# A change to a kernel

A Trainium2 kernel in Tile. Each change is traced through the code before it is run; then its result is given, and at the end why.

## The inputs

From the reference program:

~~~python
kernel_name = 'mk_sandwich_d1_jaxref_r2_a9e720'
_drawn_inputs = setup_inputs
def setup_inputs(seed: int=0):
    np.random.seed(seed)
    _w = jnp.asarray
    def _L0_attn_setup():
        import jax, jax.numpy as jnp
        import numpy as np
        H = 16
        W = 128
        NEG = -1000000000.0
        key = jax.random.key(seed)
        k1, k2 = jax.random.split(key)
        x = jax.random.normal(k1, (4, 2048, 512), dtype=jnp.float32)
        w_qkv = jax.random.normal(k2, (512, 1536), dtype=jnp.float32) * 0.02
        return {'x': x, 'w_qkv': w_qkv}
    _L0_attn_in = _L0_attn_setup()
    def _L0_ffn_setup():
        import jax, jax.numpy as jnp
        import numpy as np
        B, S, H, F, E = (8, 1024, 512, 2048, 8)
        INIT_LAMBDA = 0.2
        key = jax.random.key(seed)
        ks = jax.random.split(key, 12)
        std = 0.02
        return {'hidden_states': jax.random.normal(ks[0], (B, S, H), jnp.float32), 'gate_w1': jax.random.normal(ks[1], (H, H), jnp.float32) * 0.01, 'gate_b1': jnp.zeros((H,), jnp.float32), 'gate_w2': jax.random.normal(ks[2], (E, H), jnp.float32) * 0.01, 'gate_b2': jnp.full((E,), INIT_LAMBDA, jnp.float32), 'W1': jax.random.normal(ks[3], (F, H), jnp.float32) * std, 'b1': jax.random.normal(ks[4], (F,), jnp.float32) * std, 'W2': jax.random.normal(ks[5], (H, F), jnp.float32) * std, 'b2': jax.random.normal(ks[6], (H,), jnp.float32) * std, 'TW1': jax.random.normal(ks[7], (E, F, H), jnp.float32) * std, 'Tb1': jax.random.normal(ks[8], (E, F), jnp.float32) * std, 'TW2': jax.random.normal(ks[9], (E, H, F), jnp.float32) * std, 'Tb2': jax.random.normal(ks[10], (E, H), jnp.float32) * std}
    _L0_ffn_in = _L0_ffn_setup()
    _d = {'L0_attn_x': _L0_attn_in['x'], 'L0_attn_w_qkv': _L0_attn_in['w_qkv'], 'L0_ffn_gate_w1': _L0_ffn_in['gate_w1'], 'L0_ffn_gate_b1': _L0_ffn_in['gate_b1'], 'L0_ffn_gate_w2': _L0_ffn_in['gate_w2'], 'L0_ffn_gate_b2': _L0_ffn_in['gate_b2'], 'L0_ffn_W1': _L0_ffn_in['W1'], 'L0_ffn_b1': _L0_ffn_in['b1'], 'L0_ffn_W2': _L0_ffn_in['W2'], 'L0_ffn_b2': _L0_ffn_in['b2'], 'L0_ffn_TW1': _L0_ffn_in['TW1'], 'L0_ffn_Tb1': _L0_ffn_in['Tb1'], 'L0_ffn_TW2': _L0_ffn_in['TW2'], 'L0_ffn_Tb2': _L0_ffn_in['Tb2']}
    _x0 = _d['L0_attn_x']
    _d['L0_attn_x'] = jax.random.normal(jax.random.fold_in(jax.random.key(seed), 1), (4, 2048, 512), dtype=_x0.dtype)
    del _x0
    return _d
def setup_inputs(seed=0):
    import zlib
    import numpy as np
    out = dict(_drawn_inputs(seed))
    spreads = {'L0_ffn_gate_b1': (0.0, 0.737), 'L0_ffn_gate_b2': (0.20000000298023224, 0.2)}
    factors = {'L0_ffn_gate_w1': 3.548, 'L0_ffn_Tb1': 4.153, 'L0_ffn_Tb2': 2.72}
    for name, (base, spread) in spreads.items():
        noise = np.random.default_rng([zlib.crc32(name.encode()), seed]).standard_normal(out[name].shape)
        drawn = base * np.exp(spread * noise) if base else spread * noise
        out[name] = jnp.asarray(drawn.astype(out[name].dtype))
    for name, factor in factors.items():
        out[name] = (out[name] * factor).astype(out[name].dtype)
    return out
~~~

## The kernel

This version passes the check below. Parts that the changes do not touch are left out, as marked.

~~~python
from contextlib import ExitStack
import concourse.bass as bass
import concourse.tile as tile
from concourse import mybir
from concourse.bass import ts
from concourse.masks import make_identity
from concourse._compat import with_exitstack
F32 = mybir.dt.float32
AF = mybir.ActivationFunctionType
ALU = mybir.AluOpType
AX = mybir.AxisListType
PSUM = bass.MemoryType.PSUM
DRAM = bass.MemoryType.DRAM
P = 128
NB, L, D = 4, 2048, 512
H, E = 16, 32
W = 128
NW = L // W
KC = D // P
TB = 512
WB = TB // W
NBLK = L // TB
FF = 2048
NX = 8
FC = FF // P
HX = NX // 2
# ... lines 27 to 29 left out
def sandwich(ctx: ExitStack, tc: tile.TileContext, x, w_qkv, gw1, gb1, gw2, gb2, w1, b1, w2, b2, tw1, tb1, tw2, tb2, out):
    nc = tc.nc
    ctx.enter_context(tc.manual_schedule())
    const = ctx.enter_context(tc.tile_pool(name="const", bufs=1))
    small = ctx.enter_context(tc.tile_pool(name="small", bufs=4))
    mix = ctx.enter_context(tc.tile_pool(name="mix", bufs=2))
    wp = ctx.enter_context(tc.tile_pool(name="wp", bufs=1))
    dram = ctx.enter_context(tc.tile_pool(name="dram", bufs=1, space=DRAM))
    NBK = NB * NBLK
    NWA = NB * NW
    NS = NWA * KC
    HC = FC // 2
    Q = D // 2
    ident = const.tile([P, P], F32, name="ident")
    ones = const.tile([1, P], F32, name="ones")
    mhalf = const.tile([P, 1], F32, name="mhalf")
    g_all = [const.tile([P, NX], F32, name=f"g{b}") for b in range(NB)]
    mb1_all = [const.tile([P, FC], F32, name=f"mb1_{b}") for b in range(NB)]
    gw1_sb = const.tile([P, KC, D], F32, name="gw1_sb")
    gw2_sb = const.tile([P, KC, NX], F32, name="gw2_sb")
    gb1_sb = const.tile([P, KC], F32, name="gb1_sb")
    gb2_row = const.tile([P, NX], F32, name="gb2_row")
    gb2_col = const.tile([NX, 1], F32, name="gb2_col")
    b1_sb = const.tile([P, FC], F32, name="b1_sb")
    tb1_sb = const.tile([P, NX, FC], F32, name="tb1_sb")
    b2_sb = const.tile([1, D], F32, name="b2_sb")
    tb2_sb = const.tile([NX, D], F32, name="tb2_sb")
    x1_d = {W_: dram.tile([P, D], F32, name=f"x1d_{W_}") for W_ in range(NWA)}
    xT_d = {K: dram.tile([P, KC, TB], F32, name=f"xTd_{K}") for K in range(NBK)}
    m1_d = {
        (b, c, i): dram.tile([P, 2, n, Q], F32, name=f"m1d_{b}_{c}_{i}")
        for b in range(NB)
# ... lines 62 to 68 stand in the diff
        st = small.tile([P, 6], F32, tag="st", name=f"st_{tag}")
        nc.vector.bn_stats(st, src)
        mv = small.tile([P, 2], F32, tag="mv", name=f"mv_{tag}")
        nc.vector.bn_aggr(mv, st)
        ve = small.tile([P, 1], F32, tag="ve", name=f"ve_{tag}")
        nc.gpsimd.tensor_scalar(ve, mv[:, 1:2], EPS, None, ALU.add)
        rs = small.tile([P, 1], F32, tag="rs", name=f"rs_{tag}")
        nc.gpsimd.tensor_tensor(rs, ve, mhalf, ALU.pow)
        return mv, rs
# ... lines 78 to 153 stand in the diff
                    lhsT=gw2_sb[:, kc, :],
                    rhs=hm[:, kc : kc + 1],
                    start=(kc == 0),
                    stop=(kc == KC - 1),
# ... lines 158 to 176 stand in the diff
    win = {}
    oT_last = const.tile([P, KC, P], F32, name="oT_last")
    hsum_of = {
        b: const.tile([P, KC, NBLK], F32, name=f"hsum_{b}") for b in range(NB)
    }
    def out_transposes(W_, pt):
        for g in range(KC):
            nc.tensor.transpose(pt[:, g, :], win[W_]["oT"][:, g, :], ident)
    def out_scaled(W_, pt):
        st = win[W_]
        rden = small.tile([P, H], F32, tag="rden", name=f"rden_{W_}")
        nc.vector.reciprocal(rden, st["den"])
        a = st["a"]
        nc.vector.tensor_tensor(
            a.rearrange("p (h e) -> p h e", e=E),
            pt.rearrange("p g (r e) -> p (g r) e", e=E),
            rden.unsqueeze(2).to_broadcast([P, H, E]),
            ALU.mult,
        )
        st["sb"] = stats(a, f"b{W_}")
    def residual(W_):
        st = win[W_]
        x1 = st["x1"]
        normalize(x1, st["a"], st["sb"])
        nc.vector.tensor_tensor(x1, x1, st["x"], ALU.add)
        nc.sync.dma_start(x1_d[W_], x1)
        st["sc"] = stats(x1, f"c{W_}")
    def normed(W_):
        st = win[W_]
        normalize(st["xn2"], st["x1"], st["sc"])
    def xn2_transposes(W_, pt):
        for kc in range(KC):
            nc.tensor.transpose(pt[:, kc, :], win[W_]["xn2"][:, ts(kc, P)], ident)
    def xn2_store(W_, pt):
        K, w = divmod(W_, WB)
        xo = win[W_]["xo"]
        nc.scalar.copy(xo, pt)
        nc.sync.dma_start(xT_d[K][:, :, ts(w, P)], xo)
        del win[W_]
    xT_of, tT_of, w1_of = {}, {}, {}
    def load_block(K):
        xT_of[K] = wp.tile([P, KC, TB], F32, tag="w0", name=f"fxT_{K}")
        nc.sync.dma_start(xT_of[K], xT_d[K])
    def quarters(K):
        xT = xT_of[K]
        return [xT[:, 2 * i : 2 * i + 2, j * Q : (j + 1) * Q] for i in range(2) for j in range(2)]
    def right_sums(K):
        b11, b12, b21, b22 = quarters(K)
        t = tT_of[K] = wp.tile([P, 4, 2, Q], F32, tag="w1", name=f"tT_{K}")
        nc.vector.tensor_tensor(t[:, 0], b12, b11, ALU.subtract)
        nc.vector.tensor_tensor(t[:, 2], b22, b12, ALU.subtract)
        nc.vector.tensor_tensor(t[:, 1], b22, t[:, 0], ALU.subtract)
        nc.vector.tensor_tensor(t[:, 3], b21, t[:, 1], ALU.subtract)
# ... lines 230 to 235 stand in the diff
        ps_s = actx.enter_context(tc.tile_pool(name="ps_s", bufs=2, space=PSUM))
        ps_t = actx.enter_context(tc.tile_pool(name="ps_t", bufs=2, space=PSUM))
        ps_o = actx.enter_context(tc.tile_pool(name="ps_o", bufs=1, space=PSUM))
        ps_m = actx.enter_context(tc.tile_pool(name="ps_m", bufs=1, space=PSUM))
        def load_tile(K, t, tag, bufs):
            b, k = divmod(K, NBLK)
            xt = qkvp.tile([P, D], F32, tag=tag, bufs=bufs, name=f"{tag}_{K}_{t}")
            nc.sync.dma_start(xt, x[b, k * TB + t * P : k * TB + (t + 1) * P])
            return xt
        x_of, xs_of, xn_of, xnT_of, q_of, k_of, v_of, gT_of = {}, {}, {}, {}, {}, {}, {}, {}
        for t in range(WB):
            x_of[0, t] = load_tile(0, t, "x", 4)
        wqkv = [wp.tile([P, KC, D], F32, tag=f"w{i}", name=f"wqkv_{i}") for i in range(3)]
        for i in range(3):
            nc.sync.dma_start(wqkv[i], w_qkv[:, ts(i, D)].rearrange("(k p) o -> p k o", p=P))
        make_identity(nc, ident)
        nc.gpsimd.memset(ones, 1.0)
        nc.gpsimd.memset(mhalf, -0.5)
        def load_rest():
            nc.sync.dma_start(gw1_sb, gw1.rearrange("(k p) o -> p k o", p=P))
            nc.sync.dma_start(gw2_sb, gw2.rearrange("(k p) e -> p k e", p=P))
            nc.sync.dma_start(gb1_sb, gb1)
            nc.sync.dma_start(gb2_row, gb2.rearrange("e o -> o e").to_broadcast([P, NX]))
            nc.sync.dma_start(gb2_col, gb2)
            nc.sync.dma_start(b1_sb, b1)
            nc.sync.dma_start(tb1_sb, tb1)
            nc.sync.dma_start(b2_sb, b2)
            nc.sync.dma_start(tb2_sb, tb2)
        def norm_stats(K, t):
            xs_of[K, t] = stats(x_of[K, t], f"a{K}_{t}")
        def norm_tile(K, t):
            xn = work.tile([P, D], F32, tag="xn", name=f"xn_{K}_{t}")
            normalize(xn, x_of.pop((K, t)), xs_of.pop((K, t)))
            xn_of[K, t] = xn
        def place_tile(K, t, evac):
            if t == 0:
                xnT_of[K] = qkvp.tile([P, KC, TB], F32, tag="xnT", bufs=2, name=f"xnT_{K}")
            pt = ps_t.tile([P, KC, P], F32, tag="pt", name=f"pt_a{K}_{t}")
            xn = xn_of.pop((K, t))
            for kc in range(KC):
                nc.tensor.transpose(pt[:, kc, :], xn[:, ts(kc, P)], ident)
            evac(xnT_of[K][:, :, ts(t, P)], pt)
        def project(K, i, m, pm):
            if m == 0:
                d, name = (q_of, k_of, v_of)[i], "qkv"[i]
                d[K] = qkvp.tile([P, KC, TB], F32, tag=name, name=f"{name}_{K}")
            xnT = xnT_of[K]
            for kc in range(KC):
                if i < 2:
                    l, r = wqkv[i][:, kc, ts(m, P)], xnT[:, kc, :]
                else:
                    l, r = xnT[:, kc, ts(m, P)], wqkv[2][:, kc, :]
                nc.tensor.matmul(pm, lhsT=l, rhs=r, start=(kc == 0), stop=(kc == KC - 1))
        def projected(K, i, m, pm):
            if i == 0:
                nc.scalar.mul(q_of[K][:, m, :], pm, QSCALE)
            elif i == 1:
                nc.vector.tensor_copy(k_of[K][:, m, :], pm)
            else:
                nc.scalar.copy(v_of[K][:, m, :], pm)
        def span_of(W_):
            b, w = divmod(W_, NW)
            lo, hi = max(w - 1, 0), min(w + 1, NW - 1)
            return b * NW + lo, hi - lo + 1
        def open_window(W_):
            win[W_] = {
                "nm": small.tile([P, H], F32, tag="nm", name=f"nm_{W_}"),
                "den": small.tile([P, H], F32, tag="den", name=f"den_{W_}"),
                "pr": {},
                "prT": {},
            }
            if W_ == NWA - 1:
                win[W_]["oT"] = oT_last
                return
            win[W_] |= {
                "a": work.tile([P, D], F32, tag="a", name=f"a_{W_}"),
                "x1": work.tile([P, D], F32, tag="x1", name=f"x1_{W_}"),
                "xn2": work.tile([P, D], F32, tag="xn2", name=f"xn2_{W_}"),
                "oT": work.tile([P, KC, P], F32, tag="oT", name=f"oT_{W_}"),
                "xo": work.tile([P, KC, P], F32, tag="xo", name=f"xo_{W_}"),
                "x": load_tile(W_ // WB, W_ % WB, "xr", 3),
            }
        def scores(i):
            W_, g = divmod(i, KC)
# ... lines 320 to 322 left out
            st = win[W_]
            q = q_of[W_ // WB]
            runs = []
            for kb in sorted({j // WB for j in range(lo, lo + nk)}):
                js = [j for j in range(lo, lo + nk) if j // WB == kb]
                runs.append((kb, js[0] % WB, len(js), (js[0] - lo) * W))
            scs = [ps_s.tile([P, 2, TB], F32, tag="sc", name=f"sc_{i}_{u}") for u in range(2)]
            for r in range(4):
                rows = slice(r * E, (r + 1) * E)
                for kb, j0, nj, col in runs:
                    nc.tensor.matmul(
                        scs[r // 2][:, r % 2, col : col + nj * W],
                        lhsT=q[rows, g, ts(W_ % WB, W)],
                        rhs=k_of[kb][rows, g, j0 * W : (j0 + nj) * W],
# ... lines 337 to 339 left out
            for u in range(2):
                h = g * 4 + u * 2
                nc.vector.tensor_reduce(
                    st["nm"][:, h : h + 2], scs[u][:, :, : nk * W], AX.X, ALU.max, negate=True
                )
            st["sc", g] = scs
        def exponentials(i):
            W_, g = divmod(i, KC)
            nk = span_of(W_)[1]
            st = win[W_]
            scs = st.pop(("sc", g))
            for r in range(4):
                h = g * 4 + r
                pr = work.tile([P, 3 * W], F32, tag="pr", bufs=8, name=f"pr_{i}_{r}")
                nc.scalar.activation(
                    pr[:, : nk * W],
                    scs[r // 2][:, r % 2, : nk * W],
                    AF.Exp,
                    bias=st["nm"][:, h : h + 1],
                    accum_out=st["den"][:, h : h + 1],
                )
                st["pr"][h] = pr
        def turn(i, j):
            W_, g = divmod(i, KC)
            st = win[W_]
            pt = ps_t.tile([P, 4, W], F32, tag="pt", name=f"ptp_{i}_{j}")
# ... lines 366 to 375 stand in the diff
            lo, nk = span_of(W_)
            st = win[W_]
            if g == 0:
                st["po"] = ps_o.tile([P, KC, P], F32, tag="po", name=f"po_{W_}")
            for j in range(nk):
                kb, jj = divmod(lo + j, WB)
                prT = st["prT"].pop((g, j))
                for r in range(4):
                    h = g * 4 + r
                    nc.tensor.matmul(
                        st["po"][r * E : (r + 1) * E, g, :],
                        lhsT=v_of[kb][:, jj, h * E : (h + 1) * E],
                        rhs=prT[:, r, :],
                        start=(j == 0),
                        stop=(j == nk - 1),
                    )
            if g == KC - 1:
                nc.scalar.copy(st["oT"], st.pop("po"))
        slots = range(-16, NS + 64)
        dense = {i: None for i in slots}
        aux = {i: [] for i in slots}
        rest = {i: [] for i in slots}
        first = {i: [] for i in slots}
        for K in range(1, NBK):
            s0 = 4 * (4 * K - 5)
            if K > 1:
                for t in range(WB):
                    first[s0 + t - 6].append(lambda K=K, t=t: x_of.__setitem__((K, t), load_tile(K, t, "x", 4)))
                    rest[s0 + t - 3].append(lambda K=K, t=t: norm_stats(K, t))
                    rest[s0 + t - 2].append(lambda K=K, t=t: norm_tile(K, t))
                    aux[s0 + t].append(lambda K=K, t=t: place_tile(K, t, nc.vector.tensor_copy))
            for n, i in enumerate((0, 1, 2)):
                for m in range(KC):
                    dense[s0 + 4 + 4 * n + m] = (
# ... lines 410 to 429 stand in the diff
            fill(W_, pt)
            use(W_, pt)
        for W_ in range(NWA - 1):
            aux[4 * W_ + 4].append(lambda W_=W_: via_pt(out_transposes, out_scaled, W_, "pto"))
            rest[4 * W_ + 5].append(lambda W_=W_: residual(W_))
            rest[4 * W_ + 6].append(lambda W_=W_: normed(W_))
            aux[4 * W_ + 7].append(lambda W_=W_: via_pt(xn2_transposes, xn2_store, W_, "ptx"))
        first[240].append(lambda: load_first(0, 0, 0, wp, "w2"))
        first[240].append(lambda: load_block(0))
        rest[243].append(lambda: right_sums(0))
        for t in range(WB):
            norm_stats(0, t)
        for t in range(WB):
            norm_tile(0, t)
            place_tile(0, t, nc.scalar.copy)
        for t in range(WB):
            x_of[1, t] = load_tile(1, t, "x", 4)
        load_rest()
        for n, (i, m) in enumerate((i, m) for i in range(3) for m in range(KC)):
            if n % 2 == 0:
                pair = ps_s.tile([P, 2, TB], F32, tag="sc", name=f"pm0_{n}")
            project(0, i, m, pair[:, n % 2, :])
            projected(0, i, m, pair[:, n % 2, :])
            if n in (2, 3, 4, 5):
                norm_stats(1, n - 2)
            if n in (5, 6, 7, 8):
                norm_tile(1, n - 5)
            if n in (8, 9, 10, 11):
# ... lines 458 to 464 stand in the diff
            for f in first[i]:
                f()
            if i + 1 < NS:
                scores(i + 1)
            turn(i, 0)
            turn(i, 1)
            if i + 1 < NS:
                exponentials(i + 1)
            if dense[i]:
                pm = ps_m.tile([P, TB], F32, tag="pm", name=f"pm_{i}")
                dense[i][0](pm)
            if nk == 3:
                turn(i, 2)
            if dense[i]:
                dense[i][1](pm)
            for f in aux[i][:1]:
                f()
            values(i)
            for f in aux[i][1:]:
# ... lines 484 to 505 stand in the diff
        def left(n, which):
            i, j = divmod(which, 4)
            return w1_of[sets[n][1], i][:, :, j]
        def product(bank, factor, right, start):
            for f in range(2):
                for kc in range(2):
                    nc.tensor.matmul(
                        bank[:, f, :],
                        lhsT=factor[:, f, kc * P : (kc + 1) * P],
                        rhs=right[:, kc, :],
                        start=(start and f == 0 and kc == 0),
                        stop=True,
                        skip_group_check=True,
                    )
        def gelu(K, c, u, half, src):
            for f in range(2):
                nc.scalar.activation(
                    u[:, f, half * Q : (half + 1) * Q],
                    src[:, f, :],
                    AF.Gelu_apprx_tanh,
                    bias=mb1_all[K // NBLK][:, c + f : c + f + 1],
                )
        def begin(n):
            K, c = sets[n]
            b11, b12, b21, b22 = quarters(K)
            for cc in (c, c + HC):
                us[cc] = wts.tile([P, 2, TB], F32, tag=f"u{cc}", name=f"u{cc}_{K}")
            S = {
                "u": us[c],
                "u_": us[c + HC],
                "X": ps_x.tile([P, 2, Q], F32, tag="x", name=f"px_{n}"),
                "Z": ps_x.tile([P, 2, Q], F32, tag="z", name=f"pz_{n}"),
            }
            for name in "av":
                S[name] = io.tile([P, 2, Q], F32, tag="cp", bufs=5, name=f"cp{name}_{n}")
            product(S["X"], left(n, A11), b11, True)
            nc.scalar.copy(S["a"], S["X"])
            product(S["Z"], left(n, S1), tT_of[K][:, 0], True)
            nc.scalar.copy(S["v"], S["Z"])
            return S
        def middle(n, S, before, step):
            K, c = sets[n]
            b11, b12, b21, b22 = quarters(K)
            t, X, Z = tT_of[K], S["X"], S["Z"]
            Y = ps_y.tile([P, 2, Q], F32, tag="y", bufs=1, name=f"py_{n}")
            product(Y, left(n, A12), b21, True)
            step()
            nc.vector.tensor_tensor(S["a"], Y, S["a"], ALU.add)
            product(X, left(n, S2), t[:, 1], False)
            S["b"] = io.tile([P, 2, Q], F32, tag="cp", bufs=5, name=f"cpb_{n}")
            nc.scalar.copy(S["b"], X)
            if before:
                end(*before)
            gelu(K, c, S["u"], 0, S["a"])
            product(Z, left(n, S4), b22, False)
            step()
            nc.vector.tensor_tensor(S["b"], Z, S["b"], ALU.add)
            product(X, left(n, S3), t[:, 2], False)
            step()
            nc.vector.tensor_tensor(S["v"], X, S["v"], ALU.add)
            step()
        def end(n, S):
            K, c = sets[n]
            product(S["X"], left(n, A22), tT_of[K][:, 3], False)
# ... lines 570 to 679 stand in the diff
    L0_attn_w_qkv,
    L0_ffn_gate_w1,
    L0_ffn_gate_b1,
    L0_ffn_gate_w2,
    L0_ffn_gate_b2,
    L0_ffn_W1,
    L0_ffn_b1,
    L0_ffn_W2,
    L0_ffn_b2,
    L0_ffn_TW1,
    L0_ffn_Tb1,
    L0_ffn_TW2,
    L0_ffn_Tb2,
):
    import numpy as np
    import concourse.bacc as bacc
    from concourse.bass_utils import run_bass_kernel_spmd
    a = np.asarray
    laid = {
        "x": a(L0_attn_x),
        "w_qkv": a(L0_attn_w_qkv),
        "gw1": a(L0_ffn_gate_w1).T,
        "gb1": a(L0_ffn_gate_b1).reshape(KC, P).T,
        "gw2": a(L0_ffn_gate_w2).T,
        "gb2": a(L0_ffn_gate_b2).reshape(NX, 1),
        "w1": a(L0_ffn_W1).reshape(FC, P, KC, P).transpose(0, 3, 2, 1).reshape(FC, P, D),
        "b1": a(L0_ffn_b1).reshape(FC, P).T,
        "w2": a(L0_ffn_W2).T.reshape(FC, P, D),
        "b2": a(L0_ffn_b2).reshape(1, D),
        "tw1": a(L0_ffn_TW1).reshape(NX, FC, P, KC, P).transpose(0, 1, 4, 3, 2).reshape(NX, FC, P, D),
        "tb1": a(L0_ffn_Tb1).reshape(NX, FC, P).transpose(2, 0, 1),
        "tw2": a(L0_ffn_TW2).transpose(0, 2, 1).reshape(NX, FC, P, D),
# ... lines 712 to 715 left out
    for name in _INS:
        arr = np.ascontiguousarray(laid[name])
        arrays[f"in_{name}"] = arr
        args.append(nc.dram_tensor(f"in_{name}", arr.shape, mybir.dt.from_np(arr.dtype), kind="ExternalInput").ap())
    args.append(nc.dram_tensor("out_0", (NB, L, D), F32, kind="ExternalOutput").ap())
# ... lines 721 to 724 left out
~~~

## The check

Each version is built for the chip and then run in the instruction-level simulator with its race detector on. The run must end, and the outputs must be finite and agree with the reference within bounds. A version can fail by a data race, a semaphore race, a deadlock, NaN or inf, wrong values, a read of memory that it has not written, or a refusal by the build. The simulator fills memory that was never written with NaN and refuses most reads of bytes that still belong to an earlier tile. Tile gives a tile its slot at its first write; tiles of one tag take their slots in the order in which the code first writes them, while other ready work may be reordered; a deadlock over slots is found when the kernel is built. The race detector takes semaphore waits and drains, with what follows from them, as order. Queue order serves between TensorE's matmuls and transposes, except in the row-tile case below; on another engine it does not order a compute instruction's write after an earlier compute instruction's read, whatever the distance. It also counts as data races, when nothing orders them, two engines on one PSUM bank and 32-partition quadrant, reads included; two matmuls from different row tiles of one tiling mode into one bank and quadrant; and two Pool instructions in which different Q7 cores both read or both write the same 16 partitions, the cores being counted from each operand's start partition. A wait on an engine's compute instruction covers its earlier compute instructions. Most reads of SBUF or PSUM bytes last written under another tensor's name are refused, padding included.

## Change 1, to the kernel above

~~~diff
--- before.py
+++ after.py
@@ -62,7 +62,7 @@
         for c in range(0, HC, 2)
         for i, n in enumerate((4, 3))
     }
-    m2_d = {(b, c): dram.tile([P, 2, D], F32, name=f"m2d_{b}_{c}") for b in range(NB) for c in range(HC)}
+    m2_d = {b: dram.tile([P, 7, HC, Q], F32, name=f"m2d_{b}") for b in range(NB)}
     mb2_d = {b: dram.tile([P, D], F32, name=f"mb2d_{b}") for b in range(NB)}
     A11, A12, S1, S2, S4, S3, A22 = range(7)
     def stats(src, tag):
@@ -78,76 +78,80 @@
     def normalize(dst, src, sm):
         mv, rs = sm
         nc.vector.tensor_scalar(dst, src, mv[:, 0:1], rs, ALU.subtract, ALU.mult)
-    def mixer(b):
-        todo = [(s, c, e) for s in range(2) for c in range(HC) for e in range(NX)]
+    def mixer():
+        todo = [(b, s, c, e) for b in range(NB) for s in range(2) for c in range(HC) for e in range(NX)]
         ets, accs = {}, {}
         late = []
         def halves(t):
             return t.rearrange("(h c) p d -> c p h d", h=2)
         def load(n):
-            s, c, e = todo[n]
+            b, s, c, e = todo[n]
             base, exps = ((w1, tw1), (w2, tw2))[s]
             if e == 0:
                 acc = mix.tile([P, 2, D], F32, tag="acc", name=f"acc_{b}_{s}_{c}")
                 nc.sync.dma_start(acc, halves(base)[c])
-                accs[s, c] = acc
+                accs[b, s, c] = acc
             et = mix.tile([P, 2, D], F32, tag="exps", bufs=4, name=f"exps_{b}_{s}_{c}_{e}")
             nc.sync.dma_start(et, halves(exps[e])[c])
             ets[n] = et
-        def store_first(c, acc, sums):
-            early, later = (m1_d[b, c - c % 2, i][:, c % 2] for i in range(2))
-            nc.sync.dma_start(early[:, A11 : A12 + 1, :], acc[:, 0, :].rearrange("p (q d) -> p q d", d=Q))
-            nc.sync.dma_start(early[:, S1 : S2 + 1, :], sums[:, 0:2, :])
-            nc.sync.dma_start(later[:, S4 - 4, :], sums[:, 2, :])
-            nc.sync.dma_start(later[:, S3 - 4 : A22 - 3, :], acc[:, 1, :].rearrange("p (q d) -> p q d", d=Q))
+        def store(b, s, c, acc, sums):
+            rows = acc.rearrange("p h (q d) -> p h q d", d=Q)
+            if s == 0:
+                early, later = (m1_d[b, c - c % 2, i][:, c % 2] for i in range(2))
+                nc.sync.dma_start(early[:, A11 : A12 + 1, :], rows[:, 0])
+                nc.sync.dma_start(early[:, S1 : S2 + 1, :], sums[:, 0:2, :])
+                nc.sync.dma_start(later[:, S4 - 4, :], sums[:, 2, :])
+                nc.sync.dma_start(later[:, S3 - 4 : A22 - 3, :], rows[:, 1])
+            else:
+                nc.sync.dma_start(m2_d[b][:, A11 : A12 + 1, c, :], rows[:, :, 0, :])
+                nc.sync.dma_start(m2_d[b][:, S1 : S4 + 1, c, :], sums)
+                nc.sync.dma_start(m2_d[b][:, S3 : A22 + 1, c, :], rows[:, :, 1, :])
         for n in range(3):
             load(n)
-        for n, (s, c, e) in enumerate(todo):
+        for n, (b, s, c, e) in enumerate(todo):
             if n + 3 < len(todo):
                 load(n + 3)
             for f in late:
                 f()
             late = []
-            acc = accs[s, c]
+            acc = accs[b, s, c]
             nc.vector.scalar_tensor_tensor(acc, ets.pop(n), g_all[b][:, e : e + 1], acc, ALU.mult, ALU.add)
+            yield
             if e == NX - 1:
-                del accs[s, c]
-                if s == 0:
-                    yield
-                    a11, a12, a21, a22 = (acc[:, i, j * Q : (j + 1) * Q] for i in range(2) for j in range(2))
-                    sums = mix.tile([P, 3, Q], F32, tag="sums", bufs=1, name=f"sums_{b}_{c}")
-                    nc.vector.tensor_tensor(sums[:, 0, :], a21, a22, ALU.add)
-                    nc.vector.tensor_tensor(a21, a11, a21, ALU.subtract)
-                    nc.vector.tensor_tensor(sums[:, 1, :], sums[:, 0, :], a11, ALU.subtract)
-                    nc.vector.tensor_tensor(sums[:, 2, :], a12, sums[:, 1, :], ALU.subtract)
-                    late.append(lambda c=c, acc=acc, sums=sums: store_first(c, acc, sums))
-                else:
-                    late.append(lambda c=c, acc=acc: nc.sync.dma_start(m2_d[b, c], acc))
-            yield
+                del accs[b, s, c]
+                q = [[acc[:, h, j * Q : (j + 1) * Q] for j in range(2)] for h in range(2)]
+                a11, a12, a21, a22 = (q[i][j] if s == 0 else q[j][i] for i in range(2) for j in range(2))
+                sums = mix.tile([P, 3, Q], F32, tag="sums", bufs=1, name=f"sums_{b}_{s}_{c}")
+                nc.vector.tensor_tensor(sums[:, 0, :], a21, a22, ALU.add)
+                nc.vector.tensor_tensor(a21, a11, a21, ALU.subtract)
+                nc.vector.tensor_tensor(sums[:, 1, :], sums[:, 0, :], a11, ALU.subtract)
+                nc.vector.tensor_tensor(sums[:, 2, :], a12, sums[:, 1, :], ALU.subtract)
+                late.append(lambda b=b, s=s, c=c, acc=acc, sums=sums: store(b, s, c, acc, sums))
+                yield
         for f in late:
             f()
     def gate_matmuls(pm, xT, oc):
         for kc in range(KC):
             nc.tensor.matmul(pm, lhsT=gw1_sb[:, kc, ts(oc, P)], rhs=xT[:, kc, :], start=(kc == 0), stop=(kc == KC - 1))
-    def gate_sum(pm, K, oc, hsum, pool):
-        hr = pool.tile([P, TB], F32, tag="r", name=f"hr_{K}_{oc}")
+    def gate_sum(pm, K, oc, hsum, spare):
+        hr = spare(f"hr_{K}_{oc}")
         k = K % NBLK
         nc.scalar.activation(hr, pm, AF.Relu, bias=gb1_sb[:, oc : oc + 1], accum_out=hsum[:, oc, k : k + 1])
-    def gate_end(b, hsum, pool, ps, tag):
+    def gate_end(b, hsum, spare, bank):
         hm = small.tile([P, KC], F32, tag="hm", name=f"hm_{b}")
         gc = small.tile([NX, 1], F32, tag="gc", name=f"gc_{b}")
-        hbs, gcbs = [], []
+        hbs = []
+        gcb = small.tile([NX, P], F32, tag="gcb", bufs=1, name=f"gcb_{b}")
         def means():
             nc.vector.tensor_reduce(hm, hsum, AX.X, ALU.add)
             nc.vector.tensor_scalar(hm, hm, 1.0 / L, None, ALU.mult)
+            hb = spare(f"hb_{b}").rearrange("p (k t) -> p k t", t=P)
+            nc.vector.tensor_copy(hb, hm.unsqueeze(2).to_broadcast([P, KC, P]))
+            hbs.append(hb)
+        def experts():
+            pg = bank(f"pg_{b}")
             for kc in range(KC):
-                hb = pool.tile([P, P], F32, tag="hb", bufs=4, name=f"hb_{b}_{kc}")
-                nc.vector.tensor_copy(hb, hm[:, kc : kc + 1].to_broadcast([P, P]))
-                hbs.append(hb)
-        def experts():
-            pg = ps.tile([P, D], F32, tag=tag, bufs=3 if tag == "py" else 1, name=f"pg_{b}")
-            for kc in range(KC):
-                nc.tensor.matmul(pg[:, :NX], lhsT=hbs[kc], rhs=gw2_sb[:, kc, :], start=(kc == 0), stop=(kc == KC - 1))
+                nc.tensor.matmul(pg[:, :NX], lhsT=hbs[0][:, kc, :], rhs=gw2_sb[:, kc, :], start=(kc == 0), stop=(kc == KC - 1))
             for kc in range(KC):
                 nc.tensor.matmul(
                     pg[:NX, NX : NX + 1],
@@ -158,19 +162,17 @@
                 )
             nc.vector.tensor_tensor(g_all[b], pg[:, :NX], gb2_row, ALU.add)
             nc.vector.tensor_tensor(gc, pg[:NX, NX : NX + 1], gb2_col, ALU.add)
-            gcb = pool.tile([NX, P], F32, tag="gcb", bufs=1, name=f"gcb_{b}")
             nc.vector.tensor_copy(gcb, gc.to_broadcast([NX, P]))
-            gcbs.append(gcb)
             mb1 = mb1_all[b]
             for e in range(NX):
                 nc.vector.scalar_tensor_tensor(
                     mb1, tb1_sb[:, e, :], g_all[b][:, e : e + 1], b1_sb if e == 0 else mb1, ALU.mult, ALU.add
                 )
         def biases():
-            pb = ps.tile([P, D], F32, tag=tag, bufs=3 if tag == "py" else 1, name=f"pb_{b}")
-            nc.tensor.matmul(pb, lhsT=gcbs[0], rhs=tb2_sb, start=True, stop=False)
+            pb = bank(f"pb_{b}")
+            nc.tensor.matmul(pb, lhsT=gcb, rhs=tb2_sb, start=True, stop=False)
             nc.tensor.matmul(pb, lhsT=ones, rhs=b2_sb, start=False, stop=True)
-            mb2 = pool.tile([P, D], F32, tag="r", name=f"mb2s_{b}")
+            mb2 = spare(f"mb2s_{b}")
             nc.scalar.copy(mb2, pb)
             nc.sync.dma_start(mb2_d[b], mb2)
         return means, experts, biases
@@ -230,6 +232,7 @@
     def load_first(b, c, i, pool, tag):
         w1_of[c, i] = pool.tile([P, 2, (4, 3)[i], Q], F32, tag=tag, name=f"w1_{c}_{i}_{b}")
         nc.sync.dma_start(w1_of[c, i], m1_d[b, c, i])
+    blend = mixer()
     with ExitStack() as actx:
         qkvp = actx.enter_context(tc.tile_pool(name="qkvp", bufs=2))
         work = actx.enter_context(tc.tile_pool(name="work", bufs=2))
@@ -366,10 +369,7 @@
             for r in range(4):
                 nc.tensor.transpose(pt[:, r, :], st["pr"][g * 4 + r][:, ts(j, W)], ident)
             prT = work.tile([P, 4, W], F32, tag="prT", bufs=4, name=f"prT_{i}_{j}")
-            if j == 0:
-                nc.vector.tensor_copy(prT, pt)
-            else:
-                nc.scalar.copy(prT, pt)
+            nc.scalar.copy(prT, pt)
             st["prT"][g, j] = prT
         def values(i):
             W_, g = divmod(i, KC)
@@ -410,20 +410,24 @@
                         lambda pm, K=K, i=i, m=m: project(K, i, m, pm),
                         lambda pm, K=K, i=i, m=m: projected(K, i, m, pm),
                     )
+        def spare(name):
+            return work.tile([P, TB], F32, tag="hr", name=name)
+        def spare_bank(name):
+            return ps_m.tile([P, TB], F32, tag="pm", name=name)
         def load_gate(K):
             gT_of[K] = qkvp.tile([P, KC, TB], F32, tag="xnT", bufs=2, name=f"gT_{K}")
             nc.sync.dma_start(gT_of[K], xT_d[K])
-        gate_at = {K: 4 * (4 * (K + 3) - 5) for K in range(11)} | {11: 236, 12: 240, 13: 244, 14: 248}
+        gate_at = {K: 4 * (4 * (K + 3) - 5) for K in range(11)} | {11: 204, 12: 220, 13: 236, 14: 248}
         for K, s0 in gate_at.items():
             first[s0 - 2].append(lambda K=K: load_gate(K))
             for oc in range(KC):
                 dense[s0 + oc] = (
                     lambda pm, K=K, oc=oc: gate_matmuls(pm, gT_of[K], oc),
-                    lambda pm, K=K, oc=oc: gate_sum(pm, K, oc, hsum_of[K // NBLK], work),
+                    lambda pm, K=K, oc=oc: gate_sum(pm, K, oc, hsum_of[K // NBLK], spare),
                 )
             if K % NBLK == NBLK - 1:
                 b = K // NBLK
-                for j, f in enumerate(gate_end(b, hsum_of[b], work, ps_m, "pm")):
+                for j, f in enumerate(gate_end(b, hsum_of[b], spare, spare_bank)):
                     rest[s0 + KC + j].append(f)
         def via_pt(fill, use, W_, tag):
             pt = ps_t.tile([P, KC, P], F32, tag="pt", name=f"{tag}_{W_}")
@@ -458,7 +462,6 @@
                 place_tile(1, n - 8, nc.vector.tensor_copy)
         scores(0)
         exponentials(0)
-        blend = mixer(0)
         for i in range(NS):
             W_, g = divmod(i, KC)
             nk = span_of(W_)[1]
@@ -484,22 +487,15 @@
                 f()
             for f in rest[i]:
                 f()
-            if i >= 84 and i % 6 != 5:
-                next(blend, None)
-        for _ in blend:
-            pass
+            if i >= 84:
+                for _ in range(1 if i % 3 == 2 else 2):
+                    next(blend)
     with ExitStack() as fctx:
         wts = fctx.enter_context(tc.tile_pool(name="wts", bufs=1, reuse_waits="tile"))
         io = fctx.enter_context(tc.tile_pool(name="io", bufs=2, reuse_waits="tile"))
         ps_x = fctx.enter_context(tc.tile_pool(name="ps_x", bufs=2, space=PSUM, reuse_waits="tile"))
         ps_y = fctx.enter_context(tc.tile_pool(name="ps_y", bufs=1, space=PSUM, reuse_waits="tile"))
-        x1s, us, w2_of, mb2_of = {}, {}, {}, {}
-        def load_second(b):
-            mb2_of[b] = io.tile([P, D], F32, tag="mb2", bufs=1, name=f"mb2_{b}")
-            nc.sync.dma_start(mb2_of[b], mb2_d[b])
-            for c in range(HC):
-                w2_of[b, c] = wts.tile([P, 2, D], F32, tag=f"w2_{c}", name=f"w2_{c}_{b}")
-                nc.sync.dma_start(w2_of[b, c], m2_d[b, c])
+        x1s, us, t1s, w2s, mb2_of = {}, {}, {}, {}, {}
         sets = [(K, c) for K in range(NBK) for c in range(0, HC, 2)]
         def home(c, i):
             return (wp, "w2") if c == i == 0 else (wts, f"w1_{c}_{i}")
@@ -570,110 +566,176 @@
             gelu(K, c, S["u"], 1, S["b"])
             gelu(K, c + HC, S["u_"], 1, S["v"])
             gelu(K, c + HC, S["u_"], 0, S["X"])
+            b12, b22 = S["u"][:, :, Q:], S["u_"][:, :, Q:]
+            t1s[c] = wts.tile([P, 2, Q], F32, tag=f"t1_{c}", name=f"t1_{c}_{K}")
+            nc.gpsimd.tensor_tensor(t1s[c], b12, S["u"][:, :, :Q], ALU.subtract)
+            nc.gpsimd.tensor_tensor(b12, b22, b12, ALU.subtract)
             b, k = divmod(K, NBLK)
             if k == NBLK - 1 and b + 1 < NB:
                 for i in range(2):
                     load_first(b + 1, c, i, *home(c, i))
-        def output(K, t, closing, between):
-            b = K // NBLK
-            n = f"{K}_{t}"
-            py = ps_y.tile([P, D], F32, tag="py", bufs=3, name=f"pyo_{n}")
-            order = [c for c in range(FC) if c % HC < HC - 2] + [c for c in range(FC) if c % HC >= HC - 2]
-            for i, c in enumerate(order):
-                if i == 4 and closing:
+        order = [A11, S1, A12, S2, S4, S3, A22]
+        def load_second(g):
+            K, j = divmod(g, 7)
+            if K < NBK:
+                w2s[g] = wts.tile([P, HC, Q], F32, tag="w2s", bufs=3, name=f"w2s_{g}")
+                nc.sync.dma_start(w2s[g], m2_d[K // NBLK][:, order[j]])
+        def product2(K, j, bank, right, start, closing=None):
+            w = w2s.pop(7 * K + j)
+            for c in range(HC):
+                if c == 2 and closing:
                     end(*closing)
-                nc.tensor.matmul(
-                    py,
-                    lhsT=us[c - c % 2][:, c % 2, ts(t, P)],
-                    rhs=w2_of[b, c % HC][:, c // HC, :],
-                    start=(i == 0),
-                    stop=(i == FC - 1),
-                )
-            between()
-            y = io.tile([P, D], F32, tag="y", name=f"y_{n}")
-            nc.vector.tensor_tensor(y, py, mb2_of[b], ALU.add)
-            return y, stats(y, f"d{n}")
-        def finish(K, t, ysm):
-            y, sm = ysm
+                for t in range(2):
+                    nc.tensor.matmul(
+                        bank[:, t, :],
+                        lhsT=right(c - c % 2)[:, c % 2, ts(t, P)],
+                        rhs=w[:, c, :],
+                        start=(start and c == t == 0),
+                        stop=True,
+                        skip_group_check=True,
+                    )
+            load_second(7 * K + j + 3)
+        def bank2(tag, name):
+            return ps_y.tile([P, 2, Q], F32, tag=tag, name=name)
+        def second(K, closing, steps, load_x1):
+            mb = mb2_of[K // NBLK]
+            mlo, mhi = (mb[:, i * Q : (i + 1) * Q].unsqueeze(1).to_broadcast([P, 2, Q]) for i in range(2))
+            y = {h: io.tile([P, 2, D], F32, tag=f"y{h}", bufs=1, name=f"y{h}_{K}") for h in range(2)}
+            (c11, c21), (c12, c22) = ((y[h][:, :, :Q], y[h][:, :, Q:]) for h in range(2))
+            add = lambda out, bank, other: nc.vector.tensor_tensor(out, bank, other, ALU.add)
+            b11 = lambda c: us[c][:, :, :Q]
+            t3 = lambda c: us[c][:, :, Q:]
+            b21 = lambda c: us[c + HC][:, :, :Q]
+            b22 = lambda c: us[c + HC][:, :, Q:]
+            t1 = lambda c: t1s[c]
+            X, Z, Y = bank2("x2", f"px2_{K}"), bank2("z2", f"pz2_{K}"), bank2("y2", f"py2_{K}")
+            product2(K, 0, X, b11, True, closing)
+            steps()
+            add(c11, X, mlo)
+            yield
+            product2(K, 1, Z, t1, True)
+            steps()
+            add(c22, Z, mhi)
+            yield
+            product2(K, 2, Y, b21, True)
+            for c in range(0, HC, 2):
+                nc.gpsimd.tensor_tensor(t1s[c], b22(c), t1s[c], ALU.subtract)
+            steps()
+            add(c11, Y, c11)
+            yield
+            product2(K, 3, X, t1, False)
+            for c in range(0, HC, 2):
+                nc.gpsimd.tensor_tensor(b21(c), b21(c), t1s[c], ALU.subtract)
+            steps()
+            add(c12, X, mlo)
+            yield
+            product2(K, 4, Z, b22, False)
+            steps()
+            add(c12, Z, c12)
+            load_x1(K, 2)
+            load_x1(K, 3)
+            yield
+            product2(K, 5, X, t3, False)
+            steps()
+            add(c21, X, mhi)
+            add(c22, X, c22)
+            yield
+            Y = bank2("y2", f"py2b_{K}")
+            product2(K, 6, Y, b21, True)
+            sm = [stats(y[1][:, t, :], f"d{K}_{t + 2}") for t in range(2)]
+            steps()
+            add(c21, Y, c21)
+            for t in range(2):
+                finish(K, t + 2, y[1][:, t, :], sm[t])
+            for t in range(2):
+                pending.append((K, t, y[0][:, t, :], stats(y[0][:, t, :], f"d{K}_{t}")))
+                load_x1(K, t)
+            yield
+        def load_x1(K, t):
+            x1s[K, t] = io.tile([P, D], F32, tag="x1", name=f"fx1_{K}_{t}")
+            nc.sync.dma_start(x1s[K, t], x1_d[K * WB + t])
+        def finish(K, t, y, sm):
             b, k = divmod(K, NBLK)
-            r = io.tile([P, D], F32, tag="r", name=f"r_{K}_{t}")
-            normalize(r, y, sm)
-            nc.vector.tensor_tensor(r, r, x1s.pop((K, t)), ALU.add)
-            return lambda: nc.sync.dma_start(out[b, k * TB + t * P : k * TB + (t + 1) * P], r)
+            x1 = x1s.pop((K, t))
+            normalize(y, y, sm)
+            nc.vector.tensor_tensor(x1, x1, y, ALU.add)
+            nc.sync.dma_start(out[b, k * TB + t * P : k * TB + (t + 1) * P], x1)
         last = NWA - 1
         gT_last = []
+        places = [io.tile([P, 2, D], F32, tag=f"y{h}", bufs=1, name=f"last_{h}") for h in range(2)]
         win[last] |= {
-            n: io.tile([P, D], F32, tag=tag, name=f"{n}_last")
-            for n, tag in (("a", "y"), ("x", "x1"), ("x1", "x1"), ("xn2", "r"))
+            "a": places[0][:, 0, :],
+            "xo": places[0][:, 1, :].rearrange("p (k t) -> p k t", t=P),
+            "x1": places[1][:, 0, :],
+            "xn2": places[1][:, 1, :],
+            "x": io.tile([P, D], F32, tag="x1", name="x_last"),
         }
-        win[last]["xo"] = io.tile([P, D], F32, tag="y", name="xo_last").rearrange("p (k t) -> p k t", t=P)
-        def in_py(fill, use):
-            pt = ps_y.tile([P, KC, P], F32, tag="py", bufs=3, name=f"pl_{use.__name__}")
+        def in_bank(fill, use):
+            pt = bank2("x2", f"pl_{use.__name__}").rearrange("p a (b t) -> p (a b) t", t=P)
             fill(last, pt)
             use(last, pt)
+        def spare(name):
+            return io.tile([P, 2, Q], F32, tag="cp", bufs=5, name=name).rearrange("p a b -> p (a b)")
+        def spare_bank(name):
+            return bank2("x2", name).rearrange("p a b -> p (a b)")
         def load_gate_last():
             gT_last.append(wp.tile([P, KC, TB], F32, tag="w0", name="gT_last"))
             nc.sync.dma_start(gT_last[0], xT_d[NBK - 1])
         def gate_last(oc):
-            pm = ps_y.tile([P, TB], F32, tag="py", bufs=3, name=f"pmg_last_{oc}")
+            pm = ps_x.tile([P, 2, Q], F32, tag="xz"[oc % 2], name=f"pmg_last_{oc}").rearrange("p a b -> p (a b)")
             gate_matmuls(pm, gT_last[0], oc)
-            gate_sum(pm, NBK - 1, oc, hsum_of[NB - 1], io)
-        last_end = gate_end(NB - 1, hsum_of[NB - 1], io, ps_y, "py")
+            gate_sum(pm, NBK - 1, oc, hsum_of[NB - 1], spare)
+        last_end = gate_end(NB - 1, hsum_of[NB - 1], spare, spare_bank)
         hooks = {
-            ("set", 0): [lambda: in_py(out_transposes, out_scaled)],
+            ("set", 0): [lambda: in_bank(out_transposes, out_scaled)],
             ("set", 1): [lambda: residual(last)],
             ("set", 2): [lambda: normed(last)],
-            ("set", 3): [lambda: in_py(xn2_transposes, xn2_store)],
-            ("out", 0, 0): [lambda: gate_last(0), lambda: gate_last(1), lambda: gate_last(2), lambda: gate_last(3)],
-            ("out", 0, 1): [last_end[0]],
-            ("out", 0, 2): [last_end[1]],
-            ("out", 0, 3): [last_end[2]],
+            ("set", 3): [lambda: in_bank(xn2_transposes, xn2_store)],
+            ("product", 0, 0): [load_gate_last],
+            ("product", 0, 2): [lambda: gate_last(0), lambda: gate_last(1), lambda: gate_last(2), lambda: gate_last(3)],
+            ("set", 4): [last_end[0]],
+            ("set", 5): [last_end[1]],
+            ("set", 6): [last_end[2]],
         }
         for c in range(0, HC, 2):
             for i in range(2):
                 if c or i:
                     load_first(0, c, i, *home(c, i))
         nc.sync.dma_start(win[last]["x"], x[NB - 1, L - P :])
-        load_second(0)
-        pending, blend = None, iter(())
+        for g in range(3):
+            load_second(g)
+        pending = []
+        def step():
+            next(blend, None)
+        def steps():
+            for _ in range(2):
+                next(blend, None)
+        def nothing():
+            pass
         for K in range(NBK):
             b, k = divmod(K, NBLK)
+            if k == 0:
+                mb2_of[b] = io.tile([P, D], F32, tag="mb2", bufs=1, name=f"mb2_{b}")
+                nc.sync.dma_start(mb2_of[b], mb2_d[b])
             before = None
             for c in range(0, HC, 2):
                 n = K * (HC // 2) + c // 2
                 S = begin(n)
+                middle(n, S, before, step if K else nothing)
+                before = (n, S)
                 if pending:
-                    finish(*pending)()
-                    pending = None
-                middle(n, S, before, lambda: next(blend, None))
-                before = (n, S)
+                    finish(*pending.pop(0))
                 for f in hooks.get(("set", n), ()):
                     f()
-            if k == 0 and b + 1 < NB:
-                blend = mixer(b + 1)
-            for t in range(WB):
-                if t == 1 and K + 1 < NBK:
+            for j, _ in enumerate(second(K, before, steps, load_x1)):
+                if j == 3 and K + 1 < NBK:
                     load_block(K + 1)
-                x1s[K, t] = io.tile([P, D], F32, tag="x1", name=f"fx1_{K}_{t}")
-                nc.sync.dma_start(x1s[K, t], x1_d[K * WB + t])
-                def between():
-                    store = finish(*pending) if pending else None
-                    for j in range(6 if b == 0 else 5):
-                        next(blend, None)
-                        if j == 1 and store:
-                            store()
-                pending = K, t, output(K, t, before if t == 0 else None, between)
-                if t == 0 and K == 0:
-                    load_gate_last()
-                if t == 2 and K + 1 < NBK:
+                if j == 5 and K + 1 < NBK:
                     right_sums(K + 1)
-                for f in hooks.get(("out", K, t), ()):
+                for f in hooks.get(("product", K, j), ()):
                     f()
-            if k == NBLK - 1 and b + 1 < NB:
-                for _ in blend:
-                    pass
-                load_second(b + 1)
-        finish(*pending)()
+        for p in pending:
+            finish(*p)
 _INS = ["x", "w_qkv", "gw1", "gb1", "gw2", "gb2", "w1", "b1", "w2", "b2", "tw1", "tb1", "tw2", "tb2"]
 def kernel(
     L0_attn_x,
~~~

### Trace

1. Hunks in order.
 - `m2_d`: one DRAM tile per batch, [P,7,HC,Q].
 - `mixer()`: one generator over all four batches; `store` forms seven factors for both stages; `sums` bufs=1, `acc` bufs=2, `exps` bufs=4.
 - `gate_sum`/`gate_end`: take `spare`/`bank`; `gcb` moves to `small` bufs=1; `hb` becomes one tile.
 - `blend = mixer()` is created before phase A. `turn`: all copies on ScalarE.
 - `gate_at` 11..14 move to 204, 220, 236, 248. Pump from i>=84.
 - Phase F: `t1s`, `w2s` bufs=3, banks x2/z2/y2, y0/y1, new `second`, x1 handling, hooks.

2. Algebra of stage two. Stage one has factor A (weights) on the left and B on the right. In stage two y = u^T·W2: rows are tokens, contraction is F, and W2 is the right factor. `q[j][i]` transposes: a11=W[h0,q0], a12=q[1][0]=W[h1,q0], a21=q[0][1]=W[h0,q1], a22=W[h1,q1]. With W11=h0q0, W12=h0q1, W21=h1q0, W22=h1q1: sums0=W12+W22; a21←W11−W12; sums1=W12+W22−W11; sums2=W21−sums1=W21−W12−W22+W11.

3. Storage: slots A11, A12 take `rows[:, :, 0, :]`, which are h0q0=W11 and h1q0=W21. S1,S2,S4 take the sums. S3,A22 (5,6) take h0q1=W11−W12 and h1q1=W22. Numbering: A11=0, A12=1, S1=2, S2=3, S4=4, S3=5, A22=6; `S1 : S4 + 1` is 2:5, three slots, matching `sums` [P,3,Q]. Shapes [P,2,Q] agree for the others.

4. Products. Let U1=`us[c]`, U2=`us[c+HC]`; token halves `:Q`, `Q:`. In transposed terms rows are tokens: A11=U1[:Q], A12 (tokens lo, F hi)=U2[:Q]=b21, A21=U1[Q:], A22=U2[Q:]. C11=A11W11+A12W21: j0 `b11`×slot 0 plus j2 `b21`×slot 1 (order[2]=A12). Correct.
 t1 = U1[Q:]−U1[:Q] = A21−A11. `b12 ← b22−b12` = A22−A21 = t3. At j2 t1 ← A22−(A21−A11) = A22−A21+A11. At j3 b21 ← A12−(A22−A21+A11).
 
5. Expanding with order = [A11,S1,A12,S2,S4,S3,A22]. X0=A11W11. Z=(A21−A11)(W12+W22). j3: X+=(A22−A21+A11)(W12+W22−W11), j4: Z+=A22·S4 = A22(W21−W12−W22+W11). j5: X+=(A22−A21)(W11−W12). j6: (A12−A22+A21−A11)W22.
 c12 = X after j3 + Z after j4? The name `c12` is `y[0][:, :, Q:]`: h=0, columns high. y[h] must be token half h, since finish uses `y[1][:, t]` for t+2. `(c11, c21), (c12, c22) = ((y[h][:, :, :Q], y[h][:, :, Q:]) for h in range(2))`: first h=0 gives c11=y0 low, c21=y0 high; h=1 gives c12=y1 low, c22=y1 high. So c21 is tokens low, columns high = A11W12+A12W22.

6. Check c12 (tokens high, columns low = A21W11+A22W21). X3+Z4, where X3=A11W11+(A22−A21+A11)(W12+W22−W11), Z4=(A21−A11)(W12+W22)+A22(W21+W11−W12−W22). Sum of the (W12+W22) terms: A22−A21+A11+A21−A11−A22=0. W11: A11−A22+A21−A11+A22=A21. W21: A22. Correct. 
 c22 (tokens high, columns high): Z at j1 + X5: X5 = X3+(A22−A21)(W11−W12). Added: (A21−A11)(W12+W22)+A11W11+(A22−A21+A11)(W12+W22−W11)+(A22−A21)(W11−W12). W11: A11−A22+A21−A11+A22−A21=0. W12: A21−A11+A22−A21+A11−A22+A21=A21. W22: A21−A11+A22−A21+A11=A22. Correct.
 c21: X5+Y6: W11: 0; W12: (A22−A21+A11)−(A22−A21)=A11; W22: A22−A21+A11+A12−A22+A21−A11=A12. Correct. The biases: c11 and c12 use `mlo`, c22 and c21 use `mhi`; each once.

7. `product2` reads `right(c - c % 2)[:, c % 2, ts(t, P)]`: 2 F-chunks per tile, 2 token tiles. `start and c == t == 0` opens the bank only once, on the whole 2 KiB bank; the t=1 half finds clear bits. X [P,2,Q] F32 = 2 KiB, one bank. Z's j4 accumulates without start after the j1 evacuation. The reads between are synchronised by Tile.

8. PSUM banks in phase F: ps_x tags x,z bufs=2 = 4; ps_y tags y, x2, z2, y2 bufs=1 = 4. Total 8. `in_bank` and `spare_bank` use x2, and `pmg` uses x/z. The old py tag is gone. Phase A: unchanged tags.

9. Closing order at K=0: `second` j=0: t1s for c in 0..4 come from `end`, but c=6 (HC=8) is ended by `closing` when loop reaches c == 2. `right(c-c%2)` is lazy, so t1s[6] is only touched later. But j0 reads b11 = `us[c][:,:,:Q]`, untouched by end's GpSimd write to the high half. Good. b12 of sets 0..4 became t3, used at j5. In `end` the Pool subtraction reads b12, written by `gelu(...,1,...)` on both tiles; all are issued before.

10. Does `begin` reallocate `us[c]` while still read? Next K's begin is after second(K). t1s similarly. PE reads are in the past of the write.

11. w2s ring: bufs=3, `load_second(g+3)` after product g's matmuls: takes slot g. For K+1 at j=4..6 of last block of a batch, g reads m2_d[b+1] and requires the mixer to have written it, in program order. This is the decisive count. Mixer yields per (b,s,c): 8+1=9, and per batch 2·8·9=144; total 576. Stores for a group are issued at the next item's step (`late`), so one yield more.

12. Phase A pump: i=84..255 is 172 steps; i%3==2 gives 1: values 86,...,254 number 57. Total 2·172−57=287. Batches 0 and 1 need 288. Batch 0 complete at 144 (+1 for late). At 287 the e==7 accumulation of batch 1's last group is done. Loads run ahead, with g_all[b] read at n.

13. Gates: g_all[1] must be written before yield 145. K=7 (b=1): s0=4·(40−5)=140, experts at rest[145]. Yields by the end of i=144: 61 steps, i%3==2 count (86..143)=20, total 102. g_all[1] is in time. g_all[0]: K=3, s0=4·19=76, experts rest[81], before 84. g_all[2]: K=11 at 204..207, experts at rest[209], pump 289 later. In time.
 g_all[3]: set 5 hook. Pumping at K=0: `step if K else nothing`, so none in sets 0–3 middle; `second(0)` pumps 7·2=14: 287→301. K=1 sets 4..7: middle has four `step()` calls, 4 each. Batch 3 begins at yield 433. Far later.

14. Per block for K>=1: 4 sets×4=16 plus 14=30. Batch 1 complete needs 289, met within K=0. Batch 1's first loads `load_first(1,...)` occur at K=3 end. Batch 2 must reach 432 (stage one 361) by K=7's load: at end of K=7: 301+210=511. Stage-one batch 2 loaded in K=7's ends; yields before: after K=6, 481. Good. Second-stage loads of b=2 at K=7, j=4: above 433. Batch 3: total 576; after K=9 571, K=10 601. Needed at K=11. Good. The phase A `next(blend)` without default makes 287<576 calls, no StopIteration.

15. Batch 0 first-factor loads: `first[240]` load_first(0,0,0), pumped well past 144. `load_second` for b=0 likewise. mb2_of[b] at K=4b is loaded from mb2_d[b], written by biases; b=3 by set 6, read at K=12. Good. mb1_all[3] is used at K=12.

16. Gate inputs: K=11 at 204 needs xT_d[11], windows 44..47, stored at aux 4·47+7=195; load at first[202]. K=12: windows to 51, aux 211; load 218. K=13: windows to 55, 227; load at first[234]. K=14: windows to 59, 243; load at first[246]. Dense slots: project K=15 s0=220, dense 224..235 (4+4n+m up to 15); gate 12 uses 220..223; gate 13 236..239. K=14: project s0=204, dense 208..219; gate 11 uses 204..207. K=10 gate: s0=4·47=188, 188..191. No overlap. The pm pool takes spare_bank in rest[209], at a point where dense[209]'s pm has already been evacuated. xnT tag with bufs=2: gT_11 first written at first[202], then xnT_14 at aux[204]. Prior holders xnT_13 (projected through 203) and gT_10 (read through 191) : gT_11 takes gT_10's slot and xnT_14 takes xnT_13's. gT_12 at 218 takes gT_11's slot, free after 207; xnT_15 at 220 takes xnT_14's, read to 219. gT_13 at 234 takes gT_12's, gT_14 at 246 takes xnT_15's, read to 235. Fine.

17. `hr` ring: `hb` is used by experts one slot after means, with bufs=2 and no later hr between: rest[208] and rest[209], with gate sums not at 208. `mb2s` follows. In phase F `hb` is in the cp ring, bufs=5: taken after set 4; each set takes a, v, b = 3. Experts read it at the set 5 hook, after 3 allocations; the slot returns at the fifth. Set 5 itself needs cp slots of set 4 (a,v,b), whose `end` runs in middle(5). Order: a4,v4,b4,hb,a5,v5,b5. a5 reuses the one before a4, v5 takes a4! a4 is last read in `gelu(K, c, S["u"], 0, S["a"])` in middle 4: free. In rotation b5 takes v4, but v4 is read in `end(*before)` of set 4, called after `nc.scalar.copy(S["b"], X)` in middle(5).

18. Slot tracing of step 17, in rotation: sequence positions p: a4=p0, v4=p1, b4=p2, hb=p3, a5=p4, v5=p5→slot of a4, b5=p6→slot of v4. The write of b5 (ScalarE copy) precedes in program order `end` reading v4 by gelu on ScalarE. In rotation the tile b5 needs v4 released, and v4's last read is gelu in end(4), later on the same ScalarE queue under `manual_schedule`. Is v4 really p1? In `begin`, allocation is in order "av" and first writes a then v; b comes in middle. Normal steady state: a,v,b,a,v,b: b5 at p5 takes p0=a4, free. With hb inserted and slots in rotation, b5 takes v4's slot: a cycle. The `v4` value read: `gelu(K, c + HC, S["u_"], 1, S["v"])` is in `end`. The call `if before: end(*before)` follows the b copy.

19. Does `before` hold at set 5? n=4 is K=1, c=0; `before=(4,S)` after middle(4); the set 4 hook runs after it, `last_end[0]`, which first writes hb then. Set 5 is K=1,c=2, with before=(4,S). So the cycle stands: in rotation b5 waits for v4's release, v4's release depends on end(4), which the ScalarE queue holds behind b5. If the slot goes by any free slot rather than rotation, live tiles at b5's first write are v4, b4 (read in end by gelu too), hb (read at set 5 hook, `experts`), a5, v5: five live, bufs=5, none free. So the conclusion does not depend on rotation.

20. The gate's `hr` tiles also use cp, at product (0,2), but they are dead after their write, and `mb2s` is dead after its DMA, at set 6 hook. No further trouble. Only `hb` is live across a set. Could `experts` run earlier? It is traced after middle(5), and its tensor matmuls sit after middle(5)'s products, which themselves need the b5 chain (`product(X, left(n, S3)...)` overwrites X after the b copy). No escape by reordering.

21. Weighing: algebra, mixer counts, gates and banks close. The `cp` ring at set 5 needs six tiles with five slots, certain on every schedule; Tile finds the slot cycle at build. Forecast is a deadlock.

Verdict before the run: it deadlocks (chance of passing: 6 in 100).

### Result

The version deadlocked.

~~~text
DeadlockException: Deadlock detected!
Tile cpb_5_20429 (needed by I-20430, InstTensorCopy from kernel.py::552) is waiting for a slot of tag 'cp' of pool 'io' (bufs=5); all of that tag's slots are held by cpa_5_20402, cpb_4_20366, cpv_4_20342, cpv_5_20403, hb_3_20396.
Tile exps_2_0_2_5_20466 (needed by I-20467, InstDMACopy from kernel.py::95) is waiting for a slot of tag 'exps' of pool 'mix' (bufs=4); all of that tag's slots are held by exps_2_0_2_1_20384, exps_2_0_2_2_20388, exps_2_0_2_3_20450, exps_2_0_2_4_20462.
If the tiles on a line above must be live at the same time, raise bufs= for their tag or give some of them another tag.
  line 783, in kernel: with tile.TileContext(nc) as tc:
~~~

## Trying a fix

Steps 17 to 19 found it: `cpb_5` waits while `hb_3`, `cpv_4`, `cpb_4`, `cpa_5` and `cpv_5` fill the five `cp` slots. The `exps_2_0_2_5` line follows from the halt. `hb_3` must be read before set 5 starts; moving `experts` forward needs no extra SBUF.

~~~diff
--- before.py
+++ after.py
@@ -694,6 +694,5 @@
             ("product", 0, 0): [load_gate_last],
             ("product", 0, 2): [lambda: gate_last(0), lambda: gate_last(1), lambda: gate_last(2), lambda: gate_last(3)],
-            ("set", 4): [last_end[0]],
-            ("set", 5): [last_end[1]],
+            ("set", 4): [last_end[0], last_end[1]],
             ("set", 6): [last_end[2]],
         }
~~~

With `experts` in the set 4 hook, `hb_3` is released before `begin(5)`, so `cpb_5` finds a slot beside the four live tiles. `pg_3` uses bank x2, whose px2_0 is finished by then. `mb2s_3` at set 6 also makes five live tiles, but only its earlier DMA must end before `cpb_7`. No space is added. The remaining risk is a race or a wrong value in phase F that the build failure hid. Chance of passing: 83 in 100.

The patched version passed the check.

The patched version builds and passes, which bears out the cause and rules out a hidden second fault for the check; it was not run on a chip. The patch cures the fault and keeps every part of the change. It gives up the set 5 products issued between `means` and `experts`. The cause's "must be read before set 5 starts" is too strict: a read issued before the write of `cpb_5` would also break the cycle, and so would a sixth slot if SBUF has room for it.

## Why change 1 failed

A tile keeps its slot until its last accessor; the rule comes from the message and from Tile's releases. Under `tc.manual_schedule()` the code's order holds on each engine, so a later read on the same engine cannot pass a write that waits for a slot; a read on another engine is held only if it, or work in front of it there, needs that write or work that stands behind that write. Here the `gelu` calls of `end(4)`, which read `cpv_4` and `cpb_4`, stand behind the waiting copy on ScalarE. The matmuls of `experts`, which read `hb_3`, stand on TensorE behind `product(X, left(n, S3), t[:, 2], False)`, which must wait until that copy has read `X`. Before the change `hb` had its own tag `"hb"` with `bufs=4`, so at the copy into `S["b"]` the `cp` tag had four holders and one free slot.

On a chip. The build stops while the instructions are being ordered, so no program exists and nothing reaches a chip.

The trace in hindsight. The forecast was right, and by the true cause. Steps 17 to 19 decided it. The recounts hold: 287 calls in the first phase, 301 after K=0, 30 per later block. At least two statements are false, and neither touches the verdict. Step 5 first calls `c12` `y[0][:, :, Q:]`, which is `c21`; the same step then corrects it to the low columns of `y[1]`. Step 1 says that `gate_at` 11..14 move, but entry 14 was at 248 before the change too. The result settles the doubt in step 19 whether the conclusion needs rotation of slots: all five were held. The build failure could not test the algebra and the gate timing in steps 2 to 16; the patched version keeps both, but for the hook of `g_all[3]`, and passes.

To carry over. When a scratch tile is moved onto a tag that a software pipeline already uses, count the tiles of that tag still unreleased at each first write between the scratch tile's write and its last read, including those that the previous stage's deferred `end` still has to read.
